# A change to a kernel

A Trainium2 kernel in raw Bass. Each change is traced through the code before it is run; then its result is given, and at the end why.

## The inputs

From the reference program:

~~~python
kernel_name = 'mk_seq_postln_d1_jaxref_r4_1d5d1b'
~~~

The reference program's inputs, by name, type and shape:

~~~text
L0_attn_hidden_states: float32 [4, 512, 512]
L0_attn_Wq: float32 [512, 1024]
L0_attn_Wk: float32 [512, 1024]
L0_attn_Wv: float32 [512, 2048]
L0_attn_Wg: float32 [512, 2048]
L0_attn_Ws: float32 [512, 1024]
L0_attn_Wo: float32 [2048, 512]
L0_attn_g_norm_weight: float32 [128]
L0_ffn_U: float32 [8, 512, 64]
L0_ffn_V: float32 [8, 64, 512]
L0_ffn_W1: float32 [512, 512]
L0_ffn_b1: float32 [512]
L0_ffn_W2: float32 [512, 8]
L0_ffn_b2: float32 [8]
~~~

## The kernel

This version passes the check below. Parts that the changes do not touch are left out, as marked.

~~~python
from contextlib import ExitStack
import concourse.bass as bass
from concourse import mybir
from concourse.alu_op_type import AluOpType as ALU
ACT = mybir.ActivationFunctionType
F32 = mybir.dt.float32
F32R = mybir.dt.float32r
AX_X = mybir.AxisListType.X
P = 128
BANK = 512
B, T, D = 4, 512, 512
H, DK, DV, M = 16, 64, 128, 64
R_KEEP, K_EXP, R_EXP = 128, 8, 64
CLAMP = 32.0
EPS = 1e-5
KT = D // P
PAIRS = H // 2
CH = T // P
CELLS = PAIRS * B
VW = 2 * DV
NT = B * CH
KR = K_EXP * R_EXP
class Cell:
    def __init__(self, j, b):
        self.j, self.b = j, b
    def shifted(self, by):
        return Cell(self.j, self.b + by)
    @property
    def batch(self):
        return self.b % B
    def count(self, per_cell, k=0):
        fixed = per_cell * self.b + k
        return fixed if self.j is None else self.j * (per_cell * B) + fixed
P_USES = ["vg0", "vg1", "wo0", "wo1", "wo2", "wo3", "vg2", "vg3", "s", "q", "k", "a0", "a1"]
AHEAD = ("s", "q", "k", "a0", "a1")
def p_turn(cell, use):
    def order(number):
        if number == 0:
            return [u for u in P_USES if u[:2] != "wo"]
        if number == CELLS:
            return [u for u in P_USES if u[:2] == "wo"]
        if number == CELLS - 1:
            return [u for u in P_USES if u not in AHEAD]
        return P_USES
# ... lines 45 to 47 left out
    n, before = line[at - 2] if at >= 2 else (None, None)
    return at % 2, None if n is None else (cell.shifted(n - cell.b), before)
class Carried:
    def __init__(self, nc, ctx):
        self.nc = nc
        def sb(name, shape, dt=F32):
            return ctx.enter_context(nc.sbuf_tensor(name, shape, dt))
        def sem(name):
            return ctx.enter_context(nc.semaphore(name))
        self.acc = sb("acc", [P, NT, D])
        self.ident = sb("ident", [P, P])
        self.minus_half = sb("minus_half", [P, 2 * CH])
# ... lines 60 to 69 left out
        with ExitStack() as early:
            def later(name, shape, dt=F32):
                return early.enter_context(nc.sbuf_tensor(name, shape, dt))
# ... lines 73 to 80 left out
    def tile(self, g, t):
        return self.acc[:, g * CH + t, :]
    def prep_part(self, n, which):
        return (self.vt, self.ut)[n // KT][which][:, n % KT, :]
    def prep_turn(self, pe, n, bank_):
        if n % KT == 0:
            pe.wait_ge((self.v_in, self.u_in)[n // KT], (16, 16 * KT)[n // KT])
        k = n % KT
        if n < KT:
            blocks = [self.v_raw[:, i, k * P:(k + 1) * P] for i in range(KT)]
        else:
            blocks = [self.u_raw[:, i, 2 * k:2 * k + 2, :].rearrange("p k r -> p (k r)") for i in range(KT)]
        for i, blk in enumerate(blocks):
            last = self.nc.tensor.transpose(bank_[:, i * P:(i + 1) * P], blk, self.ident[:])
        last.then_inc(self.prep_turned, 1)
    def prep_high(self, act, n, bank_):
        act.wait_ge(self.prep_turned, n + 1)
        self.nc.scalar.activation(self.prep_part(n, 0), bank_[:], ACT.Copy).then_inc(self.prep_hi, 1)
    def prep_low(self, dve, n, bank_):
        dve.wait_ge(self.prep_hi, n + 1)
        self.nc.vector.tensor_tensor(self.prep_part(n, 1), bank_[:], self.prep_part(n, 0).bitcast(F32),
                                     ALU.subtract).then_inc(self.prep_lo, 1)
    def w1_high(self, act, kt):
        if kt == 0:
            act.wait_ge(self.w1_in, 16)
        self.nc.scalar.activation(self.w1[0][:, kt, :], self.w1_raw[:, kt, :], ACT.Copy).then_inc(self.w1_hi_done, 1)
    def w1_low(self, pool, kt):
        pool.wait_ge(self.w1_hi_done, kt + 1)
        self.nc.gpsimd.tensor_tensor(self.w1[1][:, kt, :], self.w1_raw[:, kt, :],
                                     self.w1[0][:, kt, :].bitcast(F32), ALU.subtract).then_inc(self.w1_lo_done, 1)
    def norm1_stats(self, dve, g):
        for t in range(CH):
            self.nc.vector.bn_stats(out=self.st1[:, t, :], in_=self.tile(g, t)).then_inc(self.stats1, 1)
            dve.wait_ge(self.stats1, g * CH + t + 1)
            self.nc.vector.bn_aggr(out=self.mv1[:, t, :], in_=self.st1[:, t, :]).then_inc(self.moments1, 1)
        dve.wait_ge(self.moments1, (g + 1) * CH)
        self.nc.vector.tensor_scalar(self.va1[:], self.mv1[:, :, 1], EPS, None, ALU.add).then_inc(self.var1, 1)
    def norm1_rstd(self, pool, g):
        pool.wait_ge(self.var1, g + 1)
        self.nc.gpsimd.tensor_tensor(self.rs1[:], self.va1[:], self.minus_half[:, 0:CH],
                                     ALU.pow).then_inc(self.rstd1, 1)
    def norm1_apply(self, dve, g):
        dve.wait_ge(self.rstd1, g + 1)
        for t in range(CH):
            self.nc.vector.tensor_scalar(self.tile(g, t), self.tile(g, t), self.mv1[:, t, 0:1], self.rs1[:, t:t + 1],
                                         ALU.subtract, ALU.mult).then_inc(self.x1_done, 1)
    def x_turn(self, pe, g, kt, bank_):
        pe.wait_ge(self.x1_done, (g + 1) * CH)
        for t in range(CH):
            last = self.nc.tensor.transpose(bank_[:, t * P:(t + 1) * P], self.tile(g, t)[:, kt * P:(kt + 1) * P],
                                            self.ident[:])
        last.then_inc(self.x_turned, 1)
    def x_high(self, act, g, kt, bank_):
        act.wait_ge(self.x_turned, g * KT + kt + 1)
        self.nc.scalar.activation(self.x1t[0][:, kt, :], bank_[:], ACT.Copy).then_inc(self.x_hi, 1)
    def x_low(self, dve, g, kt, bank_):
        dve.wait_ge(self.x_hi, g * KT + kt + 1)
        self.nc.vector.tensor_tensor(self.x1t[1][:, kt, :], bank_[:], self.x1t[0][:, kt, :].bitcast(F32),
                                     ALU.subtract).then_inc(self.x_lo, 1)
def build(nc, x, Wq, Wk, Wv, Wg, Ws, Wo, g_norm, U, V, W1, b1, W2, b2, out):
    with ExitStack() as whole:
        car = Carried(nc, whole)
        attention(nc, car, x, Wq, Wk, Wv, Wg, Ws, Wo, g_norm, U, V, W1, b1, b2)
        experts(nc, car, W2, out)
def attention(nc, car, x, Wq, Wk, Wv, Wg, Ws, Wo, g_norm, U, V, W1, b1, b2):
    acc, ident, minus_half = car.acc, car.ident, car.minus_half
    ctx = ExitStack()
    with ctx:
        def sb(name, shape, dt=F32):
            return ctx.enter_context(nc.sbuf_tensor(name, shape, dt))
        def bank(name):
            return ctx.enter_context(nc.psum_tensor(name, [P, BANK], F32))
        def sem(name):
            return ctx.enter_context(nc.semaphore(name))
# ... lines 155 to 180 left out
        with ExitStack() as early:
            v_hi = early.enter_context(nc.sbuf_tensor("v_hi", [P, CH - 1, VW], F32R))
            v_lo = early.enter_context(nc.sbuf_tensor("v_lo", [P, CH - 1, VW], F32R))
            e_tok_hi = early.enter_context(nc.sbuf_tensor("e_tok_hi", [P, CH - 1, P], F32R))
            e_tok_lo = early.enter_context(nc.sbuf_tensor("e_tok_lo", [P, CH - 1, P], F32R))
# ... lines 186 to 199 left out
        PB = [bank("p0"), bank("p1")]
        TB = [bank("t0"), bank("t1")]
        SB = [bank("s0"), bank("s1")]
        OB = bank("o")
        XB = bank("xb")
        XTB = [SB[1], SB[0], OB, XB]
        E_BANK, K_BANK, RZ_BANK, Y_BANK, PZ_BANK = TB[0], SB[1], TB[0], (TB[1], TB[0]), TB[1]
        O_BANK = (OB, TB[1])
# ... lines 208 to 242 left out
        def tokens(c):
            return slice(c * P, (c + 1) * P)
# ... lines 245 to 259 left out
        LANDED = {0: (0, 1), 3: (0, 3), 6: (0, 5), 1: (1, 1), 4: (1, 3), 7: (1, 4), 2: (2, 1), 5: (2, 3), 8: (2, 4)}
        PER_PAIR = (5, 4, 4)
        def wait_landed(eng, J, i):
            slot, k = LANDED[i]
            eng.wait_ge(raw_in[slot], J * (16 * PER_PAIR[slot]) + 16 * k)
        def name_of(i):
            return "sqk" if i < 3 else "vg" if i < 7 else "wo"
        def part(i, which):
            if i < 3:
                return (wsqk_hi, wsqk_lo)[which][:, i, :, :].rearrange("p k n -> p (k n)")
            if i < 7:
                return (wvg_hi, wvg_lo)[which][:, i - 3, :]
            return (wo_hi, wo_lo)[which][:, i - 7, :]
        bank_v0, bank_v1 = [PB[p_turn(Cell(None, CELLS - 1), use)[0]] for use in ("vg2", "vg3")]
        PREP = [bank_v0, bank_v1, TB[0], XB, SB[1], SB[0], bank_v0, bank_v1]
        X1 = [SB[1], SB[0], XB, OB]
        def first(cell):
            return cell.j is None and cell.b == 0
        block = ctx.enter_context(nc.Block())
        @block.sync
        def _(sp):
            xv = x.rearrange("b (n p) d -> b p n d", p=P)
            for c in range(CH):
                sp.dma_start(acc[:, c, :], xv[0, :, c, :]).then_inc(x0_in[c], 16)
            for i in range(3):
                load_piece(sp, 0, name_of(i), i)
            sp.dma_start(gn[:, 0:1], g_norm.rearrange("(p a) -> p a", a=1)).then_inc(gn_in, 16)
            for b in range(1, B - 1):
                sp.dma_start(acc[:, b * CH:(b + 1) * CH, :], xv[b]).then_inc(x_in[b], 16)
            for i in range(3, 9):
                sp.wait_ge(w_lo_done, i - 2)
                load_piece(sp, 0, name_of(i), i)
                if i == 5:
                    sp.dma_start(acc[:, (B - 1) * CH:B * CH, :], xv[B - 1]).then_inc(x_in[B - 1], 16)
            for J in range(1, PAIRS):
                for i in range(9):
                    if i == 0:
                        sp.wait_ge(w_lo_done, J * 7)
                    elif i < 3:
                        sp.wait_ge(wo_lo_done, J * 2 + (i - 2))
                    else:
                        sp.wait_ge(w_lo_done, J * 7 + (i - 2))
                    load_piece(sp, J, name_of(i), i)
            sp.wait_ge(vg_proj, CH * (CELLS - B + 1))
            sp.dma_start(car.v_raw[:], V.rearrange("k r d -> (k r) d").rearrange("(a p) d -> p a d", p=P)).then_inc(car.v_in, 16)
            for kt in range(KT):
                sp.dma_start(car.u_raw[:, kt, :, :],
                             U.rearrange("k (a p) r -> a p k r", p=P)[kt]).then_inc(car.u_in, 16)
            sp.wait_ge(vg_proj, CH * (CELLS - B + 2))
            sp.dma_start(car.w1_raw[:], W1.rearrange("(a p) n -> p a n", p=P)).then_inc(car.w1_in, 16)
            for n in range(KT):
                sp.dma_start(car.b1_col[:, n:n + 1],
                             b1[n * P:(n + 1) * P].rearrange("(p a) -> p a", a=1)).then_inc(car.small_in, 16)
            sp.dma_start(car.b2_row[:], b2.partition_broadcast(P)).then_inc(car.small_in, 16)
        def split_low(pool, J, i):
            pool.wait_ge(w_hi_done, J * 7 + (i + 1))
            nc.gpsimd.tensor_tensor(part(i, 1), raw[:, i % 3, :], part(i, 0).bitcast(F32),
                                    ALU.subtract).then_inc(w_lo_done, 1)
        def cell_gpsimd(pool, cell, J=None, last=False):
            if J is not None:
                for i in range(3):
                    split_low(pool, J, i)
            if last:
                car.norm1_rstd(pool, 0)
            pool.wait_ge(e_tok_hi_done, cell.count(1, 1))
            nc.gpsimd.tensor_tensor(e_tok_lo[:].rearrange("p c (h m) -> p c h m", h=2), e_tok[:, 0:CH - 1, 1:3, :],
                                    e_tok_hi[:].rearrange("p c (h m) -> p c h m", h=2).bitcast(F32),
                                    ALU.subtract).then_inc(e_tok_lo_done, 1)
            for c in range(CH - 1):
                pool.wait_ge(v_hi_done, cell.count(CH - 1, c + 1))
                nc.gpsimd.tensor_tensor(v_lo[:, c, :], v_tok[:, c, :], v_hi[:, c, :].bitcast(F32),
                                        ALU.subtract).then_inc(v_lo_done, 1)
            if J is not None:
                for i in range(3, 7):
                    split_low(pool, J, i)
            pool.wait_ge(ovar_done, cell.count(1, 1))
            nc.gpsimd.tensor_tensor(orstd[:], ovar[:], minus_half[:], ALU.pow).then_inc(orstd_done, 1)
        @block.gpsimd
        def _(pool):
            pool.wait_ge(own_done, 2)
            nc.gpsimd.affine_select(out=ident[:], in_=ident[:], compare_op=ALU.not_equal, fill=1.0, base=0,
                                    pattern=[[-1, P]], channel_multiplier=1).then_inc(const_done, 1)
            nc.gpsimd.affine_select(out=causal[:], in_=causal[:], compare_op=ALU.is_ge, fill=0.0, base=0,
                                    pattern=[[1, P]], channel_multiplier=-1).then_inc(const_done, 1)
            nc.gpsimd.memset(minus_half[:], -0.5).then_inc(const_done, 1)
            for i in range(7):
                split_low(pool, 0, i)
            pool.wait_ge(const_done, 3)
            cell_gpsimd(pool, Cell(None, 0))
            for n in range(1, CELLS - 1):
                cell_gpsimd(pool, Cell(None, n), (n + 1) // B if n % B == B - 1 else None)
            cell_gpsimd(pool, Cell(None, CELLS - 1), last=True)
            for kt in range(KT):
                car.w1_low(pool, kt)
        def split_high(act, J, i, release):
            wait_landed(act, J, i)
            if release is not None:
                act.wait_ge(*release)
            if i < 7:
                nc.scalar.activation(part(i, 0), raw[:, i % 3, :], ACT.Copy).then_inc(w_hi_done, 1)
            else:
                nc.scalar.activation(part(i, 0), raw[:, i % 3, :], ACT.Copy,
                                     scale=gn[:, 1:2]).then_inc(wo_hi_done, 1)
        def slots_scalar(act, m):
            act.wait_ge(s_clipped, m.count(1, 1))
            e = e_t[:, m.b % 2, :]
            nc.scalar.activation(e, e, ACT.Exp).then_inc(e_done, 1)
        def queries_scalar(act, m):
            bk, _ = p_turn(m.shifted(-1), "q")
            ps = PB[bk]
            act.wait_ge(q_proj, m.count(1, 1))
            scale = float(DK) ** -0.5
            nc.scalar.activation(q_t[:], ps[:], ACT.Copy, scale=scale).then_inc(q_done, 1)
        def keys_scalar(act, m):
            bk, _ = p_turn(m.shifted(-1), "k")
            act.wait_ge(k_proj, m.count(1, 1))
            nc.scalar.activation(k_t[:], PB[bk][:], ACT.Copy).then_inc(k_done, 1)
        def values_scalar(act, cell, c):
            bk, _ = p_turn(cell, f"vg{c}")
            act.wait_ge(vg_proj, cell.count(CH, c + 1))
            nc.scalar.activation(v_tok[:, c, :], PB[bk][:, 0:VW], ACT.Copy).then_inc(v_done, 1)
            if c >= 2 or not first(cell):
                act.wait_ge(gate_done, cell.count(CH, c - 1))
            nc.scalar.activation(th[:, c % 2, :], PB[bk][:, VW:2 * VW], ACT.Tanh,
                                 scale=0.5).then_inc(th_done, 1)
        def values_high(act, cell, c):
            act.wait_ge(v_done, cell.count(CH, c + 1))
            nc.scalar.activation(v_hi[:, c, :], v_tok[:, c, :], ACT.Copy).then_inc(v_hi_done, 1)
        def y_high(act, cell, half):
            prev = cell.shifted(-1)
            act.wait_ge(y_turned, prev.count(2, half + 1))
            nc.scalar.activation(yt_hi[:, half, :, :, :].rearrange("p c h t -> p (c h t)"), Y_BANK[half][:],
                                 ACT.Copy).then_inc(yt_hi_done, 1)
# ... lines 393 to 448 left out
        def _(act):
            def x_high(b):
                for kt in range(KT):
                    g = b * KT + kt
                    act.wait_ge(xt_turned, g + 1)
                    nc.scalar.activation(xt_hi[b][:, kt, :], XTB[g % 4][:], ACT.Copy).then_inc(xt_hi_done, 1)
            split_high(act, 0, 0, None)
            x_high(0)
            split_high(act, 0, 1, None)
            split_high(act, 0, 2, None)
            slots_scalar(act, Cell(None, 0))
            split_high(act, 0, 3, None)
            x_high(1)
            split_high(act, 0, 4, None)
            queries_scalar(act, Cell(None, 0))
            split_high(act, 0, 5, None)
            split_high(act, 0, 6, None)
            x_high(2)
            keys_scalar(act, Cell(None, 0))
            x_high(3)
            act.wait_ge(gn_in, 16)
            nc.scalar.activation(gn[:, 1:2], gn[:, 0:1], ACT.Copy, scale=0.5).then_inc(gn_half, 1)
            act.wait_ge(gn_half, 1)
            for i in (7, 8):
                split_high(act, 0, i, None)
            cell_scalar(act, Cell(None, 0))
            for n in range(1, CELLS - 1):
                cell_scalar(act, Cell(None, n), (n + 1) // B if n % B == B - 1 else None,
                            n // B if n % B == 0 else None)
            cell_scalar(act, Cell(None, CELLS - 1), last=True)
            for n in range(KT, 2 * KT):
                car.prep_high(act, n, PREP[n])
            car.w1_high(act, KT - 1)
            for kt in (0, 1, 2):
                car.x_high(act, 0, kt, X1[kt])
            y_high(act, Cell(None, CELLS), 0)
            y_high(act, Cell(None, CELLS), 1)
            car.x_high(act, 0, 3, X1[3])
        def slots_vector(dve, m):
            bk, _ = p_turn(m.shifted(-1), "s")
            dve.wait_ge(s_proj, m.count(1, 1))
            nc.vector.tensor_scalar(e_t[:, m.b % 2, :], PB[bk][:], -CLAMP, CLAMP, ALU.max,
                                    ALU.min).then_inc(s_clipped, 1)
        def sums_vector(dve, m):
            dve.wait_ge(e_done, m.count(1, 1))
            e = e_t[:, m.b % 2, :]
            nc.vector.tensor_tensor_scan(rz_t[:], e, e, 0.0, ALU.add, ALU.bypass).then_inc(z_done, 1)
        def inverse_vector(dve, m):
            dve.wait_ge(z_done, m.count(1, 1))
            nc.vector.reciprocal(rz_t[:], rz_t[:]).then_inc(rz_done, 1)
        def scores_kept(dve, m, h):
            bk, _ = p_turn(m.shifted(-1), f"a{h}")
            dve.wait_ge(scores, m.count(2, h + 1))
            nc.vector.tensor_tensor(
                ws_t[:, :, h, :], PB[bk][:].rearrange("p (c t) -> p c t", c=CH),
                causal[:].rearrange("p (a t) -> p a t", a=1).broadcast_to([P, CH, P]),
                ALU.mult).then_inc(scores_masked, 1)
        def weights_kept(dve, cell, h):
            dve.wait_ge(weights, cell.count(2, h + 1))
            nc.vector.tensor_tensor(
                ww_t[:, :, h, :], SB[h][:].rearrange("p (c t) -> p c t", c=CH),
                causal[:].rearrange("p (a t) -> p a t", a=1).broadcast_to([P, CH, P]),
                ALU.mult).then_inc(weights_masked, 1)
        def gate_vector(dve, cell, c):
            bk, _ = p_turn(cell, f"vg{c}")
            dve.wait_ge(th_done, cell.count(CH, c + 1))
            if c == 0 and not first(cell):
                dve.wait_ge(y_done, cell.count(2 * CH, 0))
            nc.vector.scalar_tensor_tensor(out=gate[:, c, :], in0=th[:, c % 2, :], scalar=1.0,
                                           in1=PB[bk][:, VW:2 * VW], op0=ALU.add,
                                           op1=ALU.mult).then_inc(gate_done, 1)
        def y_vector(dve, prev):
            dve.wait_ge(orstd_done, prev.count(1, 1))
            dve.wait_ge(gate_done, prev.count(CH, CH))
            for c in range(CH):
                for h in range(2):
                    g = c * 2 + h
                    nc.vector.scalar_tensor_tensor(
                        out=y[:, c, h, :], in0=O_BANK[h][:, c * DV:(c + 1) * DV],
                        scalar=orstd[:, g:g + 1], in1=gate[:, c, h * DV:(h + 1) * DV],
                        op0=ALU.mult, op1=ALU.mult).then_inc(y_done, 1)
        def y_low(dve, cell, half):
            prev = cell.shifted(-1)
            dve.wait_ge(yt_hi_done, prev.count(2, half + 1))
            nc.vector.tensor_tensor(yt_lo[:, half, :, :, :].rearrange("p c h t -> p (c h t)"), Y_BANK[half][:],
                                    yt_hi[:, half, :, :, :].rearrange("p c h t -> p (c h t)").bitcast(F32),
                                    ALU.subtract).then_inc(yt_lo_done, 1)
        def kept(dve, cell, c, summed, done, dst, src, rows_own):
            dve.wait_ge(summed, cell.count(CH - 1, c + 1))
            nc.vector.tensor_tensor(dst, src, rows_own, ALU.mult).then_inc(done, 1)
        def add_rows(dve, cell, c):
            prev = cell.shifted(-1)
            bk, _ = p_turn(cell, f"wo{c}")
            a = acc[:, prev.batch * CH + c, :]
            dve.wait_ge(rows, prev.count(CH, c + 1))
            nc.vector.tensor_tensor(a, PB[bk][:], a, ALU.add).then_inc(added, 1)
        def low_rows(dve, J):
            for i in (7, 8):
                dve.wait_ge(wo_hi_done, J * 2 + (i - 6))
                nc.vector.scalar_tensor_tensor(out=part(i, 1), in0=raw[:, i % 3, :], scalar=gn[:, 1:2],
                                               in1=part(i, 0).bitcast(F32), op0=ALU.mult,
                                               op1=ALU.subtract).then_inc(wo_lo_done, 1)
        def cell_vector(dve, cell, wo_J=None, last=False):
            nxt = cell.shifted(1)
            if not first(cell):
                y_vector(dve, cell.shifted(-1))
            def keep_keys(c):
                kept(dve, cell, c, hk_summed, hk_kept, hk[:, c, :], XB[:, 0:P], own[:, :, 0:M])
# ... lines 557 to 568 left out
            nc.vector.tensor_tensor(flat, OB[:], rz_tok[:].rearrange("p c n -> p (c n)"),
                                    ALU.mult).then_inc(ok_scaled, 1)
            dve.wait_ge(ok_scaled, cell.count(1, 1))
            nc.vector.tensor_reduce(top[:], groups, AX_X, ALU.max).then_inc(top_done, 1)
# ... lines 573 to 575 left out
            nc.vector.tensor_tensor(groups, groups,
                                    top[:].rearrange("p (g a) -> p g a", a=1).broadcast_to([P, 2 * CH, M]),
                                    ALU.subtract).then_inc(ok_less_top, 1)
            if not first(cell):
                add_rows(dve, cell, 1)
            dve.wait_ge(exp_done, cell.count(1, 1))
            nc.vector.tensor_tensor(pz[:].rearrange("p c h m -> p (c h m)"), flat,
                                    rz_tok[:].rearrange("p c n -> p (c n)"), ALU.mult).then_inc(pz_done, 1)
            if not first(cell):
                add_rows(dve, cell, 2)
            nc.vector.tensor_reduce(esum[:], groups, AX_X, ALU.add).then_inc(esum_done, 1)
            dve.wait_ge(esum_done, cell.count(1, 1))
            nc.vector.scalar_tensor_tensor(out=esq[:], in0=esum[:], scalar=EPS, in1=esum[:], op0=ALU.mult,
                                           op1=ALU.mult).then_inc(esq_done, 1)
            if not first(cell):
                add_rows(dve, cell, 3)
# ... lines 592 to 622 left out
            nc.vector.scalar_tensor_tensor(out=ovar[:], in0=osq[:], scalar=1.0 / DV, in1=esq[:], op0=ALU.mult,
                                           op1=ALU.add).then_inc(ovar_done, 1)
        @block.vector
        def _(dve):
            nc.vector.memset(ident[:], 0.0).then_inc(own_done, 1)
            nc.vector.memset(causal[:], 1.0).then_inc(own_done, 1)
            nc.vector.memset(own[:], 0.0).then_inc(own_done, 1)
            nc.vector.memset(e_tok[:], 0.0).then_inc(own_done, 1)
            dve.wait_ge(own_done, 4)
            nc.vector.memset(own[0:M, 0, :], 1.0).then_inc(own_done, 1)
            nc.vector.memset(own[M:P, 1, :], 1.0).then_inc(own_done, 1)
            def x_low(b):
                for kt in range(KT):
                    g = b * KT + kt
                    dve.wait_ge(xt_hi_done, g + 1)
                    nc.vector.tensor_tensor(xt_lo[b][:, kt, :], XTB[g % 4][:], xt_hi[b][:, kt, :].bitcast(F32),
                                            ALU.subtract).then_inc(xt_lo_done, 1)
            m = Cell(None, 0)
            x_low(0)
            slots_vector(dve, m)
            x_low(1)
            sums_vector(dve, m)
            x_low(2)
            x_low(3)
            dve.wait_ge(const_done, 2)
            scores_kept(dve, m, 0)
            scores_kept(dve, m, 1)
            inverse_vector(dve, m)
            dve.wait_ge(gn_half, 1)
            low_rows(dve, 0)
            dve.wait_ge(own_done, 6)
            cell_vector(dve, m)
            for n in range(1, CELLS):
                cell_vector(dve, Cell(None, n), n // B if n % B == 0 else None, last=n == CELLS - 1)
            tail = Cell(None, CELLS)
            for n in (4, 5):
                car.prep_low(dve, n, PREP[n])
            y_vector(dve, tail.shifted(-1))
            for n in (6, 7):
                car.prep_low(dve, n, PREP[n])
            y_low(dve, tail, 0)
            y_low(dve, tail, 1)
            for kt in range(KT):
                car.x_low(dve, 0, kt, X1[kt])
            for c in range(CH):
                add_rows(dve, tail, c)
# ... lines 669 to 673 left out
        def wait_read(pe, read, before):
            if before is not None:
                its_cell, use = before
                done, per_cell, k = read[use]
                pe.wait_ge(done, its_cell.count(per_cell, k))
        def split_product(out_, terms, done=None):
            n = len(terms)
            for k, ((lh, ll), (rh, rl)) in enumerate(terms):
                nc.tensor.matmul(out_, lh, rh, start=(k == 0), stop=False)
                nc.tensor.matmul(out_, lh, rl, start=False, stop=False)
                last = nc.tensor.matmul(out_, ll, rh, start=False, stop=(k == n - 1))
            return last if done is None else last.then_inc(done, 1)
        def feature_proj(pe, m, i, done, turning=False):
            bk, before = p_turn(m.shifted(-1), "sqk"[i])
# ... lines 688 to 715 left out
        def turned(bank_, blocks, done):
            for i, blk in enumerate(blocks):
                last = nc.tensor.transpose(bank_[:, i * P:(i + 1) * P], blk, ident[:])
            last.then_inc(done, 1)
        def turned_y(pe, cell, half):
            pe.wait_ge(y_done, cell.count(2 * CH, 0))
            turned(Y_BANK[half], [y[:, c, h, :] for c in (2 * half, 2 * half + 1) for h in range(2)], y_turned)
        def output_rows(pe, cell, c):
            prev = cell.shifted(-1)
            bk, before = p_turn(cell, f"wo{c}")
            wait_read(pe, p_read, before)
            pe.wait_ge(yt_lo_done, prev.count(2, c // 2 + 1))
            if c == 0:
                if prev.batch == 0:
                    pe.wait_ge(wo_lo_done, (prev.b // B) * 2 + 2)
            split_product(PB[bk][:], [((yt_hi[:, c // 2, c % 2, h, :], yt_lo[:, c // 2, c % 2, h, :]),
                                       (wo_hi[:, h, :], wo_lo[:, h, :])) for h in range(2)], rows)
        def head_blocks(banks, keys, queries, done):
            for c in range(CH):
                t = tokens(c)
                for h, own_rows in enumerate((slice(0, DK), slice(DK, P))):
                    mm = nc.tensor.matmul(banks[h][:, t], keys[own_rows, t], queries[own_rows, t],
                                          start=(c == 0), stop=True, skip_group_check=True)
                    if c == CH - 1:
                        mm.then_inc(done, 1)
        def scores_ahead(pe, m):
            pe.wait_ge(q_done, m.count(1, 1))
            pe.wait_ge(k_done, m.count(1, 1))
            head_blocks([PB[p_turn(m.shifted(-1), use)[0]] for use in ("a0", "a1")], k_t, q_t, scores)
        def cell_tensor(pe, cell, last=False):
# ... lines 746 to 752 left out
            def running_keys(c):
                if c > 0:
                    pe.wait_ge(hk_kept, cell.count(CH - 1, c))
                nc.tensor.matmul(XB[:, 0:P], k_tok[:, c, :], e_tok[:, c, 1:3, :].rearrange("p h m -> p (h m)"),
                                 start=(c == 0), stop=True, skip_group_check=True).then_inc(hk_summed, 1)
# ... lines 758 to 835 left out
        def _(pe):
            pe.wait_ge(const_done, 1)
            m = Cell(None, 0)
            for c in range(CH):
                pe.wait_ge(x0_in[c], 16)
                for kt in range(KT):
                    mm = nc.tensor.transpose(XTB[kt][:, tokens(c)], acc[:, c, kt * P:(kt + 1) * P], ident[:])
                    if c == CH - 1:
                        mm.then_inc(xt_turned, 1)
            feature_proj(pe, m, 0, s_proj, turning=True)
            for b in range(1, B):
                pe.wait_ge(x_in[b], 16)
                for kt in range(KT):
                    g = b * KT + kt
                    if g >= 4:
                        pe.wait_ge(xt_lo_done, g - 3)
                    for c in range(CH):
                        mm = nc.tensor.transpose(XTB[g % 4][:, tokens(c)], acc[:, b * CH + c, kt * P:(kt + 1) * P], ident[:])
                    mm.then_inc(xt_turned, 1)
                if b < 3:
                    feature_proj(pe, m, b, (s_proj, q_proj, k_proj)[b])
            scores_ahead(pe, m)
            cell_tensor(pe, m)
            for b in range(1, CELLS):
                cell_tensor(pe, Cell(None, b), last=b == CELLS - 1)
            tail = Cell(None, CELLS)
            for n in range(KT, 2 * KT):
                if n >= 6:
                    pe.wait_ge(car.prep_lo, n - 5)
                car.prep_turn(pe, n, PREP[n])
            for kt in (0, 1, 2):
                pe.wait_ge(car.prep_lo, min(kt + 5, 6))
                car.x_turn(pe, 0, kt, X1[kt])
            turned_y(pe, tail, 0)
            turned_y(pe, tail, 1)
            car.x_turn(pe, 0, 3, X1[3])
            pe.wait_ge(car.prep_lo, 2 * KT)
            for c in range(CH):
                output_rows(pe, tail, c)
def experts(nc, car, W2, out):
    G = B
    acc, ident, tile = car.acc, car.ident, car.tile
    (w1_hi, w1_lo), (vt_hi, vt_lo), (ut_hi, ut_lo), (x1t_hi, x1t_lo) = car.w1, car.vt, car.ut, car.x1t
    ctx = ExitStack()
    with ctx:
        def sb(name, shape, dt=F32):
            return ctx.enter_context(nc.sbuf_tensor(name, shape, dt))
        def sem(name):
            return ctx.enter_context(nc.semaphore(name))
        sb("carried", [P, car.later_tiles, KT * D])
        w2_pad = sb("w2_pad", [P, KT, P], F32R)
        ht = sb("ht", [P, KT, T])
        w = sb("w", [P, CH, K_EXP, R_EXP])
        wt_hi, wt_lo = sb("wt_hi", [P, CH, KT, P], F32R), sb("wt_lo", [P, CH, KT, P], F32R)
        alpha = sb("alpha", [P, CH, K_EXP])
        a_top, a_sum = sb("a_top", [P, CH]), sb("a_sum", [P, CH])
        st2, mv2 = sb("st2", [P, CH, 6]), sb("mv2", [P, CH, 2])
        va2, rs2 = sb("va2", [P, CH]), sb("rs2", [P, CH])
        w2_raw = sb("w2_raw", [P, KT, K_EXP])
        ht_hi, ht_lo = sb("ht_hi", [P, KT, T], F32R), sb("ht_lo", [P, KT, T], F32R)
        lt = sb("lt", [P, T])
        AB = [ctx.enter_context(nc.psum_tensor(f"a{i}", [P, BANK], F32)) for i in range(4)]
        LB = ctx.enter_context(nc.psum_tensor("l", [P, BANK], F32))
        XT = [ctx.enter_context(nc.psum_tensor(f"xt{i}", [P, BANK], F32)) for i in range(2)]
        WT = [ctx.enter_context(nc.psum_tensor("wt", [P, BANK], F32)), LB]
        w2_in, out_sent, zeroed = sem("w2_in"), sem("out_sent"), sem("zeroed")
        stats2, moments2, var2, rstd2, x2_done = sem("stats2"), sem("moments2"), sem("var2"), sem("rstd2"), sem("x2_done")
        h_proj, h_done, logits, vx = sem("h_proj"), sem("h_done"), sem("logits"), sem("vx")
        w2_hi_done, w2_lo_done = sem("w2_hi_done"), sem("w2_lo_done")
        h_hi_done, h_lo_done = sem("h_hi_done"), sem("h_lo_done")
        logits_t, lt_done, a_joined = sem("logits_t"), sem("lt_done"), sem("a_joined")
        a_biased, a_topped, a_less_top, a_exp = sem("a_biased"), sem("a_topped"), sem("a_less_top"), sem("a_exp")
        a_summed, a_inverse, alpha_done = sem("a_summed"), sem("a_inverse"), sem("alpha_done")
        w_done, w_turned, w_hi, w_lo = sem("w_done"), sem("w_turned"), sem("w_hi"), sem("w_lo")
        rows, added = sem("f_rows"), sem("f_added")
        NORM2 = ([slice(0, CH)], [slice(t, t + 1) for t in range(CH)])
        block = ctx.enter_context(nc.Block())
        @block.sync
        def _(sp):
            sp.wait_ge(zeroed, 1)
            sp.dma_start(w2_raw[:], W2.rearrange("(a p) n -> p a n", p=P)).then_inc(w2_in, 16)
            ov = out.rearrange("b (t p) d -> p b t d", p=P)
            for g in range(G):
                for t in range(CH):
                    sp.wait_ge(x2_done, g * CH + t + 1)
                    sp.dma_start(ov[:, g, t, :], acc[:, g * CH + t, :]).then_inc(out_sent, 16)
            sp.wait_ge(out_sent, 16 * G * CH)
        @block.gpsimd
        def _(pool):
            for g in range(1, G + 1):
                if g < G:
                    car.norm1_rstd(pool, g)
                for n in range(KT):
                    pool.wait_ge(h_hi_done, (g - 1) * KT + n + 1)
                    nc.gpsimd.tensor_tensor(ht_lo[:, n, :], ht[:, n, :], ht_hi[:, n, :].bitcast(F32),
                                            ALU.subtract).then_inc(h_lo_done, 1)
                for i, tiles in enumerate(NORM2[g == G]):
                    pool.wait_ge(var2, g + i)
                    nc.gpsimd.tensor_tensor(rs2[:, tiles], va2[:, tiles], car.minus_half[:, tiles],
                                            ALU.pow).then_inc(rstd2, 1)
        PE_TURNS = [("w", 0), ("w", 1), ("x", 0), ("x", 1), ("w", 2), ("x", 2), ("w", 3), ("x", 3)]
        @block.scalar
        def _(act):
            act.wait_ge(car.small_in, 16 * (KT + 1))
            def group(g, last):
                for n in range(KT):
                    act.wait_ge(h_proj, g * KT + n + 1)
                    nc.scalar.activation(ht[:, n, :], AB[n][:], ACT.Relu, bias=car.b1_col[:, n:n + 1]).then_inc(h_done, 1)
                    act.wait_ge(h_done, g * KT + n + 1)
                    nc.scalar.activation(ht_hi[:, n, :], ht[:, n, :], ACT.Copy).then_inc(h_hi_done, 1)
                if g == 0:
                    act.wait_ge(w2_in, 16)
                    nc.scalar.activation(w2_pad[:, :, 0:K_EXP], w2_raw[:], ACT.Copy).then_inc(w2_hi_done, 1)
                act.wait_ge(logits_t, g + 1)
                nc.scalar.activation(lt[:], LB[:], ACT.Copy).then_inc(lt_done, 1)
                act.wait_ge(a_less_top, g + 1)
                nc.scalar.activation(alpha[:], alpha[:], ACT.Exp).then_inc(a_exp, 1)
                for kind, k in PE_TURNS:
                    if kind == "w":
                        act.wait_ge(w_turned, g * CH + k + 1)
                        nc.scalar.activation(wt_hi[:, k, :, :].rearrange("p a t -> p (a t)"),
                                             WT[k % 2][:], ACT.Copy).then_inc(w_hi, 1)
                    elif not last:
                        car.x_high(act, g + 1, k, XT[k % 2])
            for g in range(G):
                group(g, g == G - 1)
        @block.vector
        def _(dve):
            nc.vector.memset(w2_pad[:].bitcast(F32), 0.0).then_inc(zeroed, 1)
            def add_tile(g, t):
                dve.wait_ge(rows, g * CH + t + 1)
                nc.vector.tensor_tensor(tile(g, t), AB[t][:], tile(g, t), ALU.add).then_inc(added, 1)
                dve.wait_ge(added, g * CH + t + 1)
                nc.vector.bn_stats(out=st2[:, t, :], in_=tile(g, t)).then_inc(stats2, 1)
                dve.wait_ge(stats2, g * CH + t + 1)
                nc.vector.bn_aggr(out=mv2[:, t, :], in_=st2[:, t, :]).then_inc(moments2, 1)
            def var_plus_eps(g, tiles):
                dve.wait_ge(moments2, g * CH + tiles.stop)
                nc.vector.tensor_scalar(va2[:, tiles], mv2[:, tiles, 1], EPS, None, ALU.add).then_inc(var2, 1)
            def norm2(g, i, tiles):
                dve.wait_ge(rstd2, g + i + 1)
                for t in range(tiles.start, tiles.stop):
                    nc.vector.tensor_scalar(tile(g, t), tile(g, t), mv2[:, t, 0:1], rs2[:, t:t + 1],
                                            ALU.subtract, ALU.mult).then_inc(x2_done, 1)
            def group(g, last):
                if not last:
                    car.norm1_stats(dve, g + 1)
                    car.norm1_apply(dve, g + 1)
                if g > 0:
                    norm2(g - 1, 0, NORM2[0][0])
                if g == 0:
                    dve.wait_ge(w2_hi_done, 1)
                    nc.vector.tensor_tensor(w2_pad[:, :, K_EXP:2 * K_EXP], w2_raw[:], w2_pad[:, :, 0:K_EXP].bitcast(F32),
                                            ALU.subtract).then_inc(w2_lo_done, 1)
                dve.wait_ge(logits, g + 1)
                by_token = WT[0][:].rearrange("p (t n) -> p t n", t=CH)
                nc.vector.tensor_tensor(alpha[:], by_token[:, :, 0:K_EXP],
                                        car.b2_row[:].rearrange("p (a k) -> p a k", a=1).broadcast_to([P, CH, K_EXP]),
                                        ALU.add).then_inc(a_joined, 1)
                dve.wait_ge(a_joined, g + 1)
                nc.vector.tensor_tensor(alpha[:], by_token[:, :, K_EXP:2 * K_EXP], alpha[:],
                                        ALU.add).then_inc(a_biased, 1)
                dve.wait_ge(a_biased, g + 1)
                nc.vector.tensor_reduce(a_top[:], alpha[:], AX_X, ALU.max).then_inc(a_topped, 1)
                dve.wait_ge(a_topped, g + 1)
                nc.vector.tensor_tensor(alpha[:], alpha[:],
                                        a_top[:].rearrange("p (t a) -> p t a", a=1).broadcast_to([P, CH, K_EXP]),
                                        ALU.subtract).then_inc(a_less_top, 1)
                dve.wait_ge(a_exp, g + 1)
                nc.vector.tensor_reduce(a_sum[:], alpha[:], AX_X, ALU.add).then_inc(a_summed, 1)
                dve.wait_ge(a_summed, g + 1)
                nc.vector.reciprocal(a_sum[:], a_sum[:]).then_inc(a_inverse, 1)
                dve.wait_ge(a_inverse, g + 1)
                nc.vector.tensor_tensor(alpha[:], alpha[:],
                                        a_sum[:].rearrange("p (t a) -> p t a", a=1).broadcast_to([P, CH, K_EXP]),
                                        ALU.mult).then_inc(alpha_done, 1)
                dve.wait_ge(alpha_done, g + 1)
                def weighted(t):
                    dve.wait_ge(vx, g * CH + t + 1)
                    nc.vector.tensor_tensor(
                        w[:, t, :, :], AB[t][:].rearrange("p (k r) -> p k r", k=K_EXP),
                        alpha[:, t, :].rearrange("p (k a) -> p k a", a=1).broadcast_to([P, K_EXP, R_EXP]),
                        ALU.mult).then_inc(w_done, 1)
                def w_low(k):
                    dve.wait_ge(w_hi, g * CH + k + 1)
                    nc.vector.tensor_tensor(wt_lo[:, k, :, :].rearrange("p a t -> p (a t)"), WT[k % 2][:],
                                            wt_hi[:, k, :, :].rearrange("p a t -> p (a t)").bitcast(F32),
                                            ALU.subtract).then_inc(w_lo, 1)
                for t in range(3):
                    weighted(t)
                w_low(0)
                w_low(1)
                weighted(3)
                if last:
                    w_low(2)
                    for t, tiles in enumerate(NORM2[1]):
                        add_tile(g, t)
                        var_plus_eps(g, tiles)
                        if t == 0:
                            w_low(3)
                        else:
                            norm2(g, t - 1, NORM2[1][t - 1])
                    norm2(g, CH - 1, NORM2[1][CH - 1])
                else:
                    for kind, k in PE_TURNS[2:]:
                        if kind == "w":
                            w_low(k)
                        else:
                            car.x_low(dve, g + 1, k, XT[k % 2])
                    for t in range(CH):
                        add_tile(g, t)
                    var_plus_eps(g, NORM2[0][0])
            for g in range(G):
                group(g, g == G - 1)
        @block.tensor
        def _(pe):
            def split_product(out_, terms, done):
                n = len(terms)
                for k, ((lh, ll), (rh, rl)) in enumerate(terms):
                    nc.tensor.matmul(out_, lh, rh, start=(k == 0), stop=False)
                    nc.tensor.matmul(out_, lh, rl, start=False, stop=False)
                    last = nc.tensor.matmul(out_, ll, rh, start=False, stop=(k == n - 1))
                last.then_inc(done, 1)
            def tokens(t):
                return slice(t * P, (t + 1) * P)
            def blocks(bank_, blks, done):
                for i, blk in enumerate(blks):
                    mm = nc.tensor.transpose(bank_[:, tokens(i)], blk, ident[:])
                mm.then_inc(done, 1)
            pe.wait_ge(car.w1_lo_done, KT)
            def group(g, last):
                pe.wait_ge(car.x_lo, (g + 1) * KT)
                for n in range(KT):
                    if g > 0:
                        pe.wait_ge(added, (g - 1) * CH + n + 1)
                    split_product(AB[n][:], [((w1_hi[:, kt, tokens(n)], w1_lo[:, kt, tokens(n)]),
                                              (x1t_hi[:, kt, :], x1t_lo[:, kt, :])) for kt in range(KT)], h_proj)
                def vx_tile(t):
                    pe.wait_ge(h_done, g * KT + t + 1)
                    split_product(AB[t][:], [((x1t_hi[:, kt, tokens(t)], x1t_lo[:, kt, tokens(t)]),
                                              (vt_hi[:, kt, :], vt_lo[:, kt, :])) for kt in range(KT)], vx)
                vx_tile(0)
                if g == 0:
                    pe.wait_ge(w2_lo_done, 1)
                for n in range(KT):
                    pe.wait_ge(h_lo_done, g * KT + n + 1)
                    nc.tensor.matmul(LB[:], w2_pad[:, n, :], ht_hi[:, n, :], start=(n == 0), stop=False)
                    mm = nc.tensor.matmul(LB[:], w2_pad[:, n, :], ht_lo[:, n, :], start=False, stop=(n == KT - 1))
                mm.then_inc(logits_t, 1)
                def turn_one(i):
                    kind, k = PE_TURNS[i]
                    if kind == "w":
                        pe.wait_ge(w_done, g * CH + k + 1)
                        if g * CH + k >= 2:
                            pe.wait_ge(w_lo, g * CH + k - 1)
                        blocks(WT[k % 2], [w[:, k, 2 * n:2 * n + 2, :].rearrange("p k r -> p (k r)") for n in range(KT)],
                               w_turned)
                    elif not last:
                        if k >= 2:
                            pe.wait_ge(car.x_lo, (g + 1) * KT + k - 1)
                        car.x_turn(pe, g + 1, k, XT[k % 2])
                def out_tile(t):
                    pe.wait_ge(w_lo, g * CH + t + 1)
                    split_product(AB[t][:], [((wt_hi[:, t, n, :], wt_lo[:, t, n, :]),
                                              (ut_hi[:, n, :], ut_lo[:, n, :])) for n in range(KT)], rows)
                vx_tile(1)
                pe.wait_ge(lt_done, g + 1)
                blocks(WT[0], [lt[:, tokens(t)] for t in range(CH)], logits)
                vx_tile(2)
                turn_one(0)
                turn_one(1)
                vx_tile(3)
                turn_one(2)
                turn_one(3)
                out_tile(0)
                turn_one(4)
                turn_one(5)
                out_tile(1)
                turn_one(6)
                turn_one(7)
                out_tile(2)
                out_tile(3)
            for g in range(G):
                group(g, g == G - 1)
_INS = ["L0_attn_hidden_states", "L0_attn_Wq", "L0_attn_Wk", "L0_attn_Wv", "L0_attn_Wg", "L0_attn_Ws", "L0_attn_Wo",
        "L0_attn_g_norm_weight", "L0_ffn_U", "L0_ffn_V", "L0_ffn_W1", "L0_ffn_b1", "L0_ffn_W2", "L0_ffn_b2"]
_OUT = (B, T, D)
def kernel(**inputs):
    import numpy as _np
    import concourse.bacc as _bacc
    from concourse import mybir as _mybir
    from concourse.bass_utils import run_bass_kernel_spmd as _run
    nc = _bacc.Bacc("TRN2", target_bir_lowering=False, num_devices=1)
    arrays, args = {}, []
    for name in _INS:
        a = _np.ascontiguousarray(inputs[name])
        arrays[f"in_{name}"] = a
        args.append(nc.dram_tensor(f"in_{name}", a.shape, _mybir.dt.from_np(a.dtype), kind="ExternalInput").ap())
    args.append(nc.dram_tensor("out", _OUT, _mybir.dt.float32, kind="ExternalOutput").ap())
# ... lines 1135 to 1138 left out
~~~

## The check

Each version is built for the chip and then run in the instruction-level simulator with its race detector on. The run must end, and the outputs must be finite and agree with the reference within bounds. A version can fail by a data race, a semaphore race, a deadlock, NaN or inf, wrong values, a read of memory that it has not written, or a refusal by the build. The simulator fills memory that was never written with NaN and refuses most reads of bytes that still belong to an earlier tile. The race detector takes semaphore waits and drains, with what follows from them, as order. Queue order serves between TensorE's matmuls and transposes, except in the row-tile case below; on another engine it does not order a compute instruction's write after an earlier compute instruction's read, whatever the distance. It also counts as data races, when nothing orders them, two engines on one PSUM bank and 32-partition quadrant, reads included; two matmuls from different row tiles of one tiling mode into one bank and quadrant; and two Pool instructions in which different Q7 cores both read or both write the same 16 partitions, the cores being counted from each operand's start partition. A wait on an engine's compute instruction covers its earlier compute instructions. Most reads of SBUF or PSUM bytes last written under another tensor's name are refused, padding included.

## Change 1, to the kernel above

~~~diff
--- before.py
+++ after.py
@@ -891,6 +891,7 @@
         a_top, a_sum = sb("a_top", [P, CH]), sb("a_sum", [P, CH])
         st2, mv2 = sb("st2", [P, CH, 6]), sb("mv2", [P, CH, 2])
         va2, rs2 = sb("va2", [P, CH]), sb("rs2", [P, CH])
+        st_last = sb("st_last", [P, 2, 6])
         w2_raw = sb("w2_raw", [P, KT, K_EXP])
         ht_hi, ht_lo = sb("ht_hi", [P, KT, T], F32R), sb("ht_lo", [P, KT, T], F32R)
         lt = sb("lt", [P, T])
@@ -908,7 +909,9 @@
         a_summed, a_inverse, alpha_done = sem("a_summed"), sem("a_inverse"), sem("alpha_done")
         w_done, w_turned, w_hi, w_lo = sem("w_done"), sem("w_turned"), sem("w_hi"), sem("w_lo")
         rows, added = sem("f_rows"), sem("f_added")
-        NORM2 = ([slice(0, CH)], [slice(t, t + 1) for t in range(CH)])
+        last_rows, last_added, last_stats, last_rstd = (
+            sem("last_rows"), sem("last_added"), sem("last_stats"), sem("last_rstd"))
+        HALVES = (slice(0, D // 2), slice(D // 2, D))
         block = ctx.enter_context(nc.Block())
         @block.sync
         def _(sp):
@@ -916,10 +919,13 @@
             sp.dma_start(w2_raw[:], W2.rearrange("(a p) n -> p a n", p=P)).then_inc(w2_in, 16)
             ov = out.rearrange("b (t p) d -> p b t d", p=P)
             for g in range(G):
-                for t in range(CH):
+                for t in range(CH - (g == G - 1)):
                     sp.wait_ge(x2_done, g * CH + t + 1)
                     sp.dma_start(ov[:, g, t, :], acc[:, g * CH + t, :]).then_inc(out_sent, 16)
-            sp.wait_ge(out_sent, 16 * G * CH)
+            for i, cols in enumerate(HALVES):
+                sp.wait_ge(x2_done, G * CH + i)
+                sp.dma_start(ov[:, G - 1, CH - 1, cols], acc[:, G * CH - 1, cols]).then_inc(out_sent, 16)
+            sp.wait_ge(out_sent, 16 * (G * CH + 1))
         @block.gpsimd
         def _(pool):
             for g in range(1, G + 1):
@@ -929,10 +935,13 @@
                     pool.wait_ge(h_hi_done, (g - 1) * KT + n + 1)
                     nc.gpsimd.tensor_tensor(ht_lo[:, n, :], ht[:, n, :], ht_hi[:, n, :].bitcast(F32),
                                             ALU.subtract).then_inc(h_lo_done, 1)
-                for i, tiles in enumerate(NORM2[g == G]):
-                    pool.wait_ge(var2, g + i)
-                    nc.gpsimd.tensor_tensor(rs2[:, tiles], va2[:, tiles], car.minus_half[:, tiles],
-                                            ALU.pow).then_inc(rstd2, 1)
+                if g < G:
+                    pool.wait_ge(var2, g)
+                    nc.gpsimd.tensor_tensor(rs2[:], va2[:], car.minus_half[:, 0:CH], ALU.pow).then_inc(rstd2, 1)
+            for t in range(CH):
+                pool.wait_ge(moments2, (G - 1) * CH + t + 1)
+                nc.gpsimd.tensor_scalar(rs2[:, t:t + 1], mv2[:, t, 1:2], EPS, -0.5, ALU.add,
+                                        ALU.pow).then_inc(last_rstd, 1)
         PE_TURNS = [("w", 0), ("w", 1), ("x", 0), ("x", 1), ("w", 2), ("x", 2), ("w", 3), ("x", 3)]
         @block.scalar
         def _(act):
@@ -969,20 +978,32 @@
                 nc.vector.bn_stats(out=st2[:, t, :], in_=tile(g, t)).then_inc(stats2, 1)
                 dve.wait_ge(stats2, g * CH + t + 1)
                 nc.vector.bn_aggr(out=mv2[:, t, :], in_=st2[:, t, :]).then_inc(moments2, 1)
-            def var_plus_eps(g, tiles):
-                dve.wait_ge(moments2, g * CH + tiles.stop)
-                nc.vector.tensor_scalar(va2[:, tiles], mv2[:, tiles, 1], EPS, None, ALU.add).then_inc(var2, 1)
-            def norm2(g, i, tiles):
-                dve.wait_ge(rstd2, g + i + 1)
-                for t in range(tiles.start, tiles.stop):
-                    nc.vector.tensor_scalar(tile(g, t), tile(g, t), mv2[:, t, 0:1], rs2[:, t:t + 1],
-                                            ALU.subtract, ALU.mult).then_inc(x2_done, 1)
+            def var_plus_eps(g):
+                dve.wait_ge(moments2, (g + 1) * CH)
+                nc.vector.tensor_scalar(va2[:], mv2[:, :, 1], EPS, None, ALU.add).then_inc(var2, 1)
+            def norm2(g, t, cols=slice(0, D)):
+                whole_tile = tile(g, t)
+                nc.vector.tensor_scalar(whole_tile[:, cols], whole_tile[:, cols], mv2[:, t, 0:1], rs2[:, t:t + 1],
+                                        ALU.subtract, ALU.mult).then_inc(x2_done, 1)
+            def norm2_last(t, cols):
+                dve.wait_ge(last_rstd, t + 1)
+                for c in cols:
+                    norm2(G - 1, t, c)
+            def add_half(i):
+                whole_tile = tile(G - 1, CH - 1)
+                dve.wait_ge(last_rows, i + 1)
+                nc.vector.tensor_tensor(whole_tile[:, HALVES[i]], AB[CH - 1][:, HALVES[i]], whole_tile[:, HALVES[i]],
+                                        ALU.add).then_inc(last_added, 1)
+                dve.wait_ge(last_added, i + 1)
+                nc.vector.bn_stats(out=st_last[:, i, :], in_=whole_tile[:, HALVES[i]]).then_inc(last_stats, 1)
             def group(g, last):
                 if not last:
                     car.norm1_stats(dve, g + 1)
                     car.norm1_apply(dve, g + 1)
                 if g > 0:
-                    norm2(g - 1, 0, NORM2[0][0])
+                    dve.wait_ge(rstd2, g)
+                    for t in range(CH):
+                        norm2(g - 1, t)
                 if g == 0:
                     dve.wait_ge(w2_hi_done, 1)
                     nc.vector.tensor_tensor(w2_pad[:, :, K_EXP:2 * K_EXP], w2_raw[:], w2_pad[:, :, 0:K_EXP].bitcast(F32),
@@ -1028,14 +1049,18 @@
                 weighted(3)
                 if last:
                     w_low(2)
-                    for t, tiles in enumerate(NORM2[1]):
+                    for t in range(CH - 1):
                         add_tile(g, t)
-                        var_plus_eps(g, tiles)
                         if t == 0:
                             w_low(3)
                         else:
-                            norm2(g, t - 1, NORM2[1][t - 1])
-                    norm2(g, CH - 1, NORM2[1][CH - 1])
+                            norm2_last(t - 1, [slice(0, D)])
+                    add_half(0)
+                    norm2_last(CH - 2, [slice(0, D)])
+                    add_half(1)
+                    dve.wait_ge(last_stats, 2)
+                    nc.vector.bn_aggr(out=mv2[:, CH - 1, :], in_=st_last[:]).then_inc(moments2, 1)
+                    norm2_last(CH - 1, HALVES)
                 else:
                     for kind, k in PE_TURNS[2:]:
                         if kind == "w":
@@ -1044,7 +1069,7 @@
                             car.x_low(dve, g + 1, k, XT[k % 2])
                     for t in range(CH):
                         add_tile(g, t)
-                    var_plus_eps(g, NORM2[0][0])
+                    var_plus_eps(g)
             for g in range(G):
                 group(g, g == G - 1)
         @block.tensor
@@ -1114,7 +1139,14 @@
                 turn_one(6)
                 turn_one(7)
                 out_tile(2)
-                out_tile(3)
+                if not last:
+                    out_tile(3)
+                else:
+                    pe.wait_ge(w_lo, G * CH)
+                    for cols in HALVES:
+                        split_product(AB[3][:, cols], [((wt_hi[:, 3, n, :], wt_lo[:, 3, n, :]),
+                                                        (ut_hi[:, n, cols], ut_lo[:, n, cols])) for n in range(KT)],
+                                      last_rows)
             for g in range(G):
                 group(g, g == G - 1)
 _INS = ["L0_attn_hidden_states", "L0_attn_Wq", "L0_attn_Wk", "L0_attn_Wv", "L0_attn_Wg", "L0_attn_Ws", "L0_attn_Wo",
~~~

### Trace

1. The diff, hunk by hunk.
 - New SBUF tensor `st_last` [P, 2, 6], 48 bytes a partition.
 - `NORM2` goes; four semaphores `last_rows`, `last_added`, `last_stats`, `last_rstd` and `HALVES` = columns 0:256 and 256:512 arrive.
 - Sync: tiles 0 to 14 are stored whole, tile 15 in two column halves; `x2_done` waits 16 and 17, final `out_sent` wait 16 * 17.
 - Pool: for g = 1..3 one `rs2[:]` power on `var2`; then four `tensor_scalar` into `rs2[:, t:t + 1]` from `mv2[:, t, 1:2]`, counted in `last_rstd`.
 - Vector helpers: `var_plus_eps(g)`, `norm2(g, t, cols)`, `norm2_last`, `add_half`; `norm2` for the previous group now waits `rstd2` in `group`.
 - Vector last group: three `add_tile`, then `add_half(0)`, tile 14's norm, `add_half(1)`, `bn_aggr` of `st_last`, two half norms.
 - Tensor last group: `out_tile(3)` becomes two products into `AB[3][:, 0:256]` and `AB[3][:, 256:512]`, each counting `last_rows`.

2. Store counts. Vector's `x2_done` reaches 12 over groups 0 to 2, where group g+1 normalizes group g. The last group adds 13, 14, 15 for tiles 12 to 14, then 16 and 17 for the halves. Sync waits g * 4 + t + 1 up to 15, then `G * CH + i` = 16, 17. Stores are 15 + 2 = 17, and the end waits 16 * 17 = 272. Each column half is stored only after its own norm, and the second norm writes other columns than the first store reads. Counts agree.

3. Does the Pool loop hang or read early? `var2` is incremented by groups 0, 1, 2, giving 1, 2, 3; Pool waits 1, 2, 3, gives `rstd2` 1, 2, 3, and Vector in group g = 1..3 waits `rstd2` at g. At g = 4 Pool does the `h_lo` work and no power. Then it waits `moments2` at 13, 14, 15, 16. Vector's `add_tile(3, 0..2)` gives 13 to 15, and `bn_aggr(... in_=st_last[:]).then_inc(moments2, 1)` gives 16. The `last_rstd` waits are 1 to 4. No missing count.

4. Is `rs2[:, t]` overwritten while the norm of group 2 still reads it? That norm stands at the start of Vector's group 3; Pool's write waits on `moments2` 13, a later Vector instruction. A wait on an engine's compute instruction covers its earlier compute instructions, so this closes. The new Pool operands are all SBUF, as the Trainium skill's PSUM page requires for GpSimd. Pool reads the `mv2` column that the awaited `bn_aggr` wrote, while Vector writes other columns.

5. Is `mv2[:, t, :]` rewritten in group 3 while an earlier `norm2(2, t)` reads it? Between them Vector waits `rows`, which PE counts after `w_lo` 13, itself a Vector instruction behind that norm. Ordered. `st_last` has both rows written by `add_half` before `dve.wait_ge(last_stats, 2)` and the aggregate, so nothing unwritten is read. Each half's `bn_stats` waits on its `last_added`, at 1 and 2. The two partial statistics have equal counts of 256, so the aggregate stands for the 512 columns.

6. Can the tail deadlock? PE runs `out_tile(2)`, then `pe.wait_ge(w_lo, G * CH)` = 16. Vector's order is `w_low(2)`, `add_tile(3, 0)` on `rows` 13, `w_low(3)`, which gives `w_lo` 16. `rows` 13 comes from `out_tile(0)`, earlier on PE. `w_hi` 16 needs `turn_one(6)`, also earlier on PE. `add_tile(3, 2)` needs `rows` 15 from `out_tile(2)`. Then `add_half(0)` needs `last_rows` 1. No cycle.

7. Are the first matmuls into `AB[3]` safe against earlier readers? Vector's last read there is `weighted(3)`, before `w_low(3)`; the `w_lo` 16 wait covers it. Scalar's relu read of `AB[3]` lies before the `h_done` wait of `vx_tile(3)`. Safe.

8. Does `start=(k == 0)` of the second half damage the first half? The Trainium skill's PSUM page states that such a matmul clears the written bits over the whole 2 KiB bank but not the data. By then the first half has all 12 of its matmuls issued, and matmuls complete in order, so its sum is finished. Values survive.

9. Does Vector read `AB[3]` while PE still writes it? `AB[3]` is `psum_tensor("a3", [P, BANK], F32)`: 512 fp32, exactly one bank, all four quadrants. PE's loop over `HALVES` issues 12 matmuls for columns 0:256, of which the last counts `last_rows` to 1, and then at once 12 matmuls for columns 256:512, with no wait between; the second `last_rows` count is 2. Vector in `add_half(0)` does `dve.wait_ge(last_rows, i + 1)`, that is 1, and then reads `AB[CH - 1][:, HALVES[0]]`. That orders the read after the first 12 matmuls only.

10. Is there another edge that keeps the second 12 away? PE has no wait on `last_added` or on anything after `w_lo` 16, which Vector gave before `add_tile(3, 1)`. On Vector's side, the preceding work, `add_tile(3, 2)` and `norm2_last(1, ...)`, waits `rows` 15 and `last_rstd` 2, both earlier than the second half. `dve.wait_ge(last_rows, 2)` comes only in `add_half(1)`, after the read. So the read of columns 0:256 and the 12 writes to columns 256:512 are unordered. The columns are disjoint, but the bank and quadrants are the same. The PSUM page says to guard by bank and quadrant rather than by address, and that a TensorE write with a VectorE read at disjoint columns still collides. The check counts this as a data race.

11. The other places. `add_half(1)` waits for `last_rows` 2, after which PE writes nothing to the bank. `norm2_last(3, HALVES)` waits `last_rstd` 4, reached only after both adds, statistics and the aggregate. These close. The 48 bytes of growth and four more semaphores are small.

12. Weighing: counts, statistics and stores hold together, and the numbers would be right if the engines kept apart. The one fault is the shared bank in steps 9 and 10. No wait orders that pair on any schedule, so the detector should report it at `add_half(0)` against the second half's matmuls. The forecast is a data race on PSUM bank `AB[3]`.

Verdict before the run: it fails with a data race (chance of passing: 4 in 100).

### Result

The version was refused by the build.

~~~text
AssertionError: tensor_scalar on nc.gpsimd: op0=add and op1=pow must each be one of bypass, add, subtract, mult, max, min, is_equal, is_gt, is_ge, is_le, is_lt, the Pool engine's TENSOR_SCALAR op set (neuron-cc: NCC_IXCG966 "Instruction engine check failed (Pool)"; a bit-vector op pair is a Vector-engine-only form there, NCC_IBIR766). not_equal and the bit-vector ops run on nc.vector.tensor_scalar; divide, pow, mod and abs_max on neither engine's tensor_scalar
  line 1167, in kernel: build(nc, *args)
  line 144, in build: experts(nc, car, W2, out)
  line 929, in experts: @block.gpsimd
  line 943, in _: nc.gpsimd.tensor_scalar(rs2[:, t:t + 1], mv2[:, t, 1:2], EPS, -0.5, ALU.add,
~~~

## Trying a fix

The build refuses the Pool call `nc.gpsimd.tensor_scalar(rs2[:, t:t + 1], mv2[:, t, 1:2], EPS, -0.5, ALU.add, ALU.pow)`: `pow` is outside Pool's TENSOR_SCALAR set, while `add` is inside it. Change 1 fused the epsilon and the power there; the version before raised with `tensor_tensor` and `minus_half`. A repair must supply both steps in legal forms, with a wait between them, since the power reads what the add wrote. Keeping both on Pool retains the removal of Vector's add. No other printed Pool call has the slip. The refusal also hides the race found in steps 9 and 10: after `last_rows` 1, Vector reads `AB[3]` while the second half is written there. That half needs another bank; `AB[0]` is free, because `w_lo` 16 follows `add_tile(3, 0)`.

~~~diff
--- before.py
+++ after.py
@@ -912,5 +912,7 @@
         last_rows, last_added, last_stats, last_rstd = (
             sem("last_rows"), sem("last_added"), sem("last_stats"), sem("last_rstd"))
+        last_var = sem("last_var")
         HALVES = (slice(0, D // 2), slice(D // 2, D))
+        HALF_BANKS = (AB[CH - 1], AB[0])
         block = ctx.enter_context(nc.Block())
         @block.sync
@@ -941,5 +943,7 @@
             for t in range(CH):
                 pool.wait_ge(moments2, (G - 1) * CH + t + 1)
-                nc.gpsimd.tensor_scalar(rs2[:, t:t + 1], mv2[:, t, 1:2], EPS, -0.5, ALU.add,
+                nc.gpsimd.tensor_scalar(va2[:, t:t + 1], mv2[:, t, 1:2], EPS, None, ALU.add).then_inc(last_var, 1)
+                pool.wait_ge(last_var, t + 1)
+                nc.gpsimd.tensor_tensor(rs2[:, t:t + 1], va2[:, t:t + 1], car.minus_half[:, t:t + 1],
                                         ALU.pow).then_inc(last_rstd, 1)
         PE_TURNS = [("w", 0), ("w", 1), ("x", 0), ("x", 1), ("w", 2), ("x", 2), ("w", 3), ("x", 3)]
@@ -993,5 +997,5 @@
                 whole_tile = tile(G - 1, CH - 1)
                 dve.wait_ge(last_rows, i + 1)
-                nc.vector.tensor_tensor(whole_tile[:, HALVES[i]], AB[CH - 1][:, HALVES[i]], whole_tile[:, HALVES[i]],
+                nc.vector.tensor_tensor(whole_tile[:, HALVES[i]], HALF_BANKS[i][:, HALVES[i]], whole_tile[:, HALVES[i]],
                                         ALU.add).then_inc(last_added, 1)
                 dve.wait_ge(last_added, i + 1)
@@ -1144,6 +1148,6 @@
                 else:
                     pe.wait_ge(w_lo, G * CH)
-                    for cols in HALVES:
-                        split_product(AB[3][:, cols], [((wt_hi[:, 3, n, :], wt_lo[:, 3, n, :]),
+                    for half_bank, cols in zip(HALF_BANKS, HALVES):
+                        split_product(half_bank[:, cols], [((wt_hi[:, 3, n, :], wt_lo[:, 3, n, :]),
                                                         (ut_hi[:, n, cols], ut_lo[:, n, cols])) for n in range(KT)],
                                       last_rows)
~~~

Pool now adds, waits `last_var` at 1 to 4, and raises through `tensor_tensor`. Its write to `va2` follows its own power of group 3 through `rstd2` 3, Vector, and `moments2` 13. The halves use `AB[3]` and `AB[0]`, so Vector's first read shares no bank with the second product. New risks are one more semaphore, the Pool form with a `None` scalar, and the not yet built `bn_aggr` of two rows; all seem small. Chance of passing: 88 in 100.

The patched version passed the check.

The pass confirms that the split Pool form builds and that the banks and counts hold in the check; it was not run on a chip. The patch cures the refusal. It gives up the fused instruction, adding a Pool instruction and a wait per tile, but keeps the column halves. The bank move was not tested alone, so that hunk is not proven necessary. Vector's add with `var2`, as before the change, was another place to mend.

## Why change 1 failed

Each operation of a Pool `tensor_scalar` must belong to the set that the build's message lists; the rule comes from that message and needs no order of events. Moving the call to Vector would not help, since `pow` is on neither engine's `tensor_scalar`. Before the change, Vector added `EPS` into `va2`, and Pool raised it by `tensor_tensor` against `car.minus_half`, so `pow` never stood in a `tensor_scalar`.

On a chip. The build refuses this version, so no program exists and nothing reaches a chip.

The trace in hindsight. Step 4 missed the fault. It passed the new Pool instruction with "The new Pool operands are all SBUF", which tests the operands' memory but never whether `ALU.add` with `ALU.pow` is legal in a Pool `tensor_scalar`. Step 1 had listed the instruction without its operations.

The printed code gave a warning: it adds `EPS` in a Vector `tensor_scalar`, writes `va2`, and only then uses a Pool `tensor_tensor` with `ALU.pow` against a tensor filled with -0.5. No printed `tensor_scalar` in the first kernel uses `ALU.pow`. Fusing the two steps was thus a new form whose legality was open, and the message settled it.

Step 12 called the bank conflict "The one fault" and forecast a data race. A build refusal precedes any simulator race. Steps 9 and 10 trace a real missing order, between Vector's read of the first half and the tensor engine's writes of the second half in the same bank, but no run shows that race: the failing version never reached the simulator, and the patched version puts the second half in `AB[0]`.

To carry over. When a change fuses two instructions into one, such as add and `pow` into a Pool `tensor_scalar`, check each operation against that instruction's set on that engine as well as the operands' memory, before looking for races.
